# A change to a kernel

A Trainium2 kernel in Tile. Each change is traced through the code before it is run; then its result is given, and at the end why.

## The inputs

The reference program's inputs, by name, type and shape:

~~~text
L0_attn_x: float32 [1, 4096, 256]
L0_attn_Wq: float32 [256, 256]
L0_attn_bq: float32 [256]
L0_attn_Wk: float32 [256, 256]
L0_attn_bk: float32 [256]
L0_attn_Wv: float32 [256, 256]
L0_attn_bv: float32 [256]
L0_attn_Wo: float32 [256, 256]
L0_attn_bo: float32 [256]
L0_attn_dp_w1: float32 [256, 128]
L0_attn_dp_b1: float32 [128]
L0_attn_ln_g: float32 [128]
L0_attn_ln_b: float32 [128]
L0_attn_dp_w2: float32 [128, 1]
L0_attn_dp_b2: float32 [1]
L0_attn_g_w1: float32 [1, 16]
L0_attn_g_b1: float32 [16]
L0_attn_g_w2: float32 [16, 1]
L0_attn_g_b2: float32 [1]
L0_ffn_w_shared_in: float32 [256, 512]
L0_ffn_w_shared_out: float32 [256, 256]
L0_ffn_w1_shared: float32 [256, 512]
L0_ffn_w2: float32 [8, 256, 256]
L0_ffn_w_gate: float32 [256, 8]
L0_ffn_gate_bias: float32 [8]
L0_c: float32 [1, 256]
L0_wmod: float32 [256, 1536]
L1_attn_Wq: float32 [256, 256]
L1_attn_Wk: float32 [256, 256]
L1_attn_Wv: float32 [256, 256]
L1_attn_Wb: float32 [256, 4]
L1_attn_Wgamma: float32 [256, 4]
L1_attn_rot_logit: float32 [4]
L1_attn_conv_q: float32 [256, 4]
L1_attn_conv_k: float32 [256, 4]
L1_attn_conv_v: float32 [256, 4]
L1_attn_o_norm_w: float32 [64]
L1_attn_Wo: float32 [256, 256]
L1_attn_frac_conv_w: float32 [4, 256, 2]
L1_attn_frac_gate_w: float32 [256, 1]
L1_attn_frac_gate_b: float32 [1]
L1_attn_mixer_norm_w: float32 [256]
L1_ffn_weight_q: int8 [256, 256]
L1_ffn_weight_scale: float32 [256]
L1_ffn_bias: float32 [256]
L1_c: float32 [1, 256]
L1_wmod: float32 [256, 1536]
~~~

## The kernel

This version passes the check below. Parts that the changes do not touch are left out, as marked.

~~~python
from contextlib import ExitStack
import concourse.bass as bass
import concourse.tile as tile
from concourse import mybir
from concourse._compat import with_exitstack
F32 = mybir.dt.float32
F32R = mybir.dt.float32r
BF16 = mybir.dt.bfloat16
I8 = mybir.dt.int8
I32 = mybir.dt.int32
AF = mybir.ActivationFunctionType
ALU = mybir.AluOpType
AX = mybir.AxisListType
PSUM = bass.MemoryType.PSUM
P = 128
S = 4096
C = 256
NT = S // P
NB = S // 512
MASKED = -1e30
LN_EPS = 1e-5
V_N = 16 * 17 + 15
AHEAD = 4
HIGH = -4096
ROUND = 12582912.0
K_ID = 0
K_ONE = K_ID + P
K_RANK = K_ONE + 1
K_N = K_RANK + 8
C_QK = 0
C_KQ = C_QK + P
C_N = C_KQ + P
D_INC = 0
D_CH = D_INC + P
D_EYE = D_CH + 4
D_N = D_EYE + 16 * 32
LEAD = 26
RATE = 14 / 15
KEPT = 9
def _constants():
# ... lines 41 to 60 left out
    trig = np.concatenate([np.cos(ang), np.sin(ang)], axis=1).astype(f)
    return {"const_k": k, "const_causal": causal, "const_delta": delta, "const_trig": trig}
def _straightest(low, high):
    path, n = [float(low[0])], len(low) - 1
    while len(path) <= n:
        x, y = len(path) - 1, path[-1]
        least, most, at_least, at_most = -1e9, 1e9, n, n
        for z in range(x + 1, n + 1):
            a, b = (low[z] - y) / (z - x), (high[z] - y) / (z - x)
            if a > most:
                at, slope = at_most, most
                break
            if b < least:
                at, slope = at_least, least
                break
            if a >= least:
                least, at_least = a, z
            if b <= most:
                most, at_most = b, z
        else:
            at, slope = at_least, max(least, 0.0)
        path += [y + slope * (w - x) for w in range(x + 1, at + 1)]
    return path
class _Net:
    def __init__(self, ctx, tc, a, out):
        self.ctx, self.tc, self.nc, self.a, self.out = ctx, tc, tc.nc, a, out
        self.n = 0
    def t(self, pool, shape, tag, dt=F32, bufs=None):
        self.n += 1
        more = {} if bufs is None else {"bufs": bufs}
        return pool.tile(shape, dt, tag=tag, name=f"{tag}_{self.n}", **more)
    def rows(self, pool, vec, n, tag):
        t = self.t(pool, [P, n], tag)
        self.nc.sync.dma_start(out=t, in_=vec.partition_broadcast(P))
        return t
    def cols(self, pool, vec, n, tag):
        t = self.t(pool, [P, n], tag)
        self.nc.sync.dma_start(out=t, in_=vec.rearrange("(k p) -> p k", p=P))
        return t
    def weight(self, pool, w, n, tag):
        t = self.t(pool, [P, 2, n], tag)
        self.nc.sync.dma_start(out=t, in_=w.rearrange("(k p) n -> p k n", p=P))
        return t
    def power(self, pool, src, n, tag):
        r = self.t(pool, [P, n], tag)
        self.nc.gpsimd.tensor_tensor(r, src, self.mhalf[:, 0:n], ALU.pow)
        return r
    def normed(self, pool, x, tag):
        nc = self.nc
# ... lines 110 to 121 left out
    def transposed(self, psum, tag, src, outs, scale, bias):
        nc = self.nc
        for k in range(2):
            ps = self.t(psum, [P, 512], tag)
            for s in range(4):
                nc.tensor.transpose(
                    ps[:, s * P : (s + 1) * P], src[:, s, k * P : (k + 1) * P], self.ident
                )
            nc.scalar.activation(
                outs[k], ps, AF.Identity, bias=bias[:, k : k + 1], scale=scale[:, k : k + 1]
            )
    def mm(self, out, lhsT, rhs, start=True, skip=False):
        self.tc.keep_in_program_order(
            self.nc.tensor.matmul(out, lhsT, rhs, start=start, stop=True, skip_group_check=skip)
        )
    def setup(self):
        nc, a = self.nc, self.a
        self.const = cp = self.ctx.enter_context(self.tc.tile_pool(name="const", bufs=1))
        self.k = self.t(cp, [P, K_N], "k")
        nc.sync.dma_start(out=self.k, in_=a["const_k"])
        self.ident = self.k[:, K_ID : K_ID + P]
        self.identb = self.t(cp, [P, P], "identb", BF16)
        nc.vector.tensor_copy(self.identb, self.ident)
        self.mhalf = self.t(cp, [P, 8], "mhalf")
        nc.vector.memset(self.mhalf, -0.5)
        with self.tc.tile_pool(name="modw", bufs=2) as wp, self.tc.tile_pool(
# ... lines 148 to 150 left out
    def modulation(self, layer, wp, pp):
# ... lines 152 to 161 left out
        ps = self.t(pp, [P, 8], "pc")
        for n, part in enumerate((0, 1, 3, 4)):
            for ch in range(2):
                for k in range(2):
# ... lines 166 to 177 left out
        for part, name in ((2, "ga"), (5, "gb"), (3, "sbr"), (4, "cbr")):
            if layer == 0 and part in (3, 4):
                continue
            pr = self.t(pp, [P, C], "pr")
# ... lines 182 to 188 left out
            elif name == "cbr":
                nc.vector.tensor_scalar(row, pr, 1.0, None, ALU.add)
            else:
                g = self.t(wp, [P, C], "g")
                nc.vector.tensor_copy(g, pr)
# ... lines 194 to 200 left out
            m[name] = row
        return m
    def attention(self):
        nc, tc, a = self.nc, self.tc, self.a
        ap_ = self.ctx_attn
        self.vall = self.t(ap_, [P, NT, V_N], "vall")
        self.kts = [[self.t(ap_, [P, S], f"kt{i}{p}", F32R) for p in range(2)] for i in range(2)]
        for pair in self.kts:
            for kt in pair:
                nc.gpsimd.memset(kt.bitcast(F32), 1.0)
        nc.gpsimd.memset(self.vall, 1.0)
        dp = self.ctx.enter_context(tc.tile_pool(name="halves", bufs=1, space=bass.MemoryType.DRAM))
        self.kd = self.t(dp, [3 * C, S], "kd")
        self.qd = self.t(dp, [3 * C, S], "qd")
        causal = self.t(ap_, [P, C_N], "causal", BF16)
        nc.gpsimd.dma_start(out=causal, in_=a["const_causal"])
        self.masks = []
        for at in (C_QK, C_KQ):
            four = self.t(ap_, [P, 4, P], f"mask{at}", BF16)
            nc.vector.tensor_copy(four, causal[:, at : at + P].unsqueeze(1).to_broadcast([P, 4, P]))
            self.masks.append(four)
        self.mxs = [self.t(ap_, [P, 4, 4, 2 + NB], f"mx{i}") for i in range(2)]
        for m in self.mxs:
            nc.gpsimd.memset(m, MASKED)
        steps = [(0, T) for T in range(4)]
        for g in range(3):
            steps += [(g, 7), (g + 1, 0), (g, 6), (g + 1, 1), (g, 5), (g, 4), (g + 1, 2), (g + 1, 3)]
        self.steps = steps + [(3, T) for T in (7, 6, 5, 4)]
        with ExitStack() as c:
            e = c.enter_context
            self.qp = e(tc.tile_pool(name="q", bufs=AHEAD))
            self.rowp = e(tc.tile_pool(name="rowp", bufs=2))
            self.ps_m = e(tc.tile_pool(name="ps_m", bufs=2, space=PSUM))
            self.order_maxima()
            self.attn_inputs()
            self.pexp = e(tc.tile_pool(name="pexp", bufs=10))
            self.small = e(tc.tile_pool(name="asmall", bufs=2))
            self.ps_e = e(tc.tile_pool(name="ps_e", bufs=3, space=PSUM))
            self.ps_o = e(tc.tile_pool(name="ps_o", bufs=1, space=PSUM))
            self.interleave()
    def order_maxima(self):
        steps = self.steps
        self.halves_of = [2 * (4 * T + 3) for _, T in steps]
        order = []
        for k, n in enumerate(self.halves_of):
            order += [(k, False)] * 3 + ([(k - 1, True)] if k else []) + [(k, False)] * (n - 3)
        order.append((len(steps) - 1, True))
        self.order = order
        self.need = [order.index((k, True)) + 1 for k in range(len(steps))]
        self.first = [order.index((k, False)) for k in range(len(steps))] + [len(order)]
        self.streams, self.q, self.done = {}, {}, 0
    def ahead(self, upto):
        while self.done < upto:
            k, _ = self.order[self.done]
            if k not in self.streams:
                self.streams[k] = iter(self.maxima(*self.steps[k], k))
            next(self.streams[k])()
            self.done += 1
    def interleave(self):
        steps, need, first, order, ahead = self.steps, self.need, self.first, self.order, self.ahead
        start = [sum(self.halves_of[:k]) for k in range(len(steps) + 1)]
        last = {g: max(i for i, step in enumerate(steps) if step[0] == g) for g, _ in steps}
        low, high = [self.done] * (start[-1] + 1), [len(order)] * (start[-1] + 1)
        for k in range(len(steps)):
            for at in range(max(start[k] - 4, 0), len(low)):
                low[at] = max(low[at], need[k])
            for at in range(start[k], start[k + 1] + 1):
                loaded = k + AHEAD - (k > 0 and at < start[k] + 4)
                high[at] = min(high[at], first[min(loaded, len(steps))])
        pace = _straightest(low, [max(h, l) for h, l in zip(high, low)])
        self.load_keys(1)
        values, tail = None, None
        for i, (g, T) in enumerate(steps):
            if i and i + AHEAD - 1 < len(steps):
                self.load_queries(*steps[i + AHEAD - 1])
            for of, at in last.items():
                if at == i - 1 and of + 2 < 4:
                    self.load_keys(of + 2)
            ahead(need[i])
            for n, (logits, made) in enumerate(self.weighted(g, T)):
                for half in range(2):
                    logits[half]()
                    ahead(round(pace[start[i] + 2 * n + half + 1]))
                    if half and tail is not None:
                        tail()
                        tail = None
                    if values is not None:
                        tail = values(half) or tail
                values = made
        values(0)
        values(1)()
    def load_keys(self, g, b=None):
        cols = slice(0, S) if b is None else slice(512 * b, 512 * (b + 1))
        for h in range(4):
            pair, par = divmod(h, 2)
            r = 48 * (4 * g + h)
            self.nc.sync.dma_start(
                out=self.kts[g % 2][pair][64 * par : 64 * par + 48, cols].bitcast(F32),
                in_=self.kd[r : r + 48, cols],
            )
    def load_queries(self, g, T):
        cols = slice(512 * T, 512 * (T + 1))
        qs = [self.t(self.qp, [P, 512], f"q{pair}", F32R) for pair in range(2)]
        for h in range(4):
            pair, par = divmod(h, 2)
            r = 48 * (4 * g + h)
            self.nc.sync.dma_start(
                out=qs[pair][64 * par : 64 * par + 48, :].bitcast(F32), in_=self.qd[r : r + 48, cols]
            )
        self.q[g, T] = qs
    def attn_inputs(self):
        nc, tc, a = self.nc, self.tc, self.a
        m = self.mods[0]
        gate = self.t(self.ctx_attn, [P, NT], "gate")
        with tc.tile_pool(name="aw", bufs=1) as wp, tc.tile_pool(name="ain", bufs=2) as ip, tc.tile_pool(
            name="aps", bufs=4, space=PSUM
        ) as pp:
# ... lines 318 to 343 left out
            for b in range(NB):
                x4 = self.t(ip, [P, 4, C], "x4")
                nc.sync.dma_start(out=x4, in_=xs[:, 4 * b : 4 * b + 4, :])
                self.normed(ip, x4, "a")
                cols = slice(512 * b, 512 * (b + 1))
                hT = self.t(ip, [P, 2, 512], "hT")
                self.transposed(pp, "ps", x4, [hT[:, k, :] for k in range(2)], m["ca"], m["sa"])
# ... lines 351 to 369 left out
                for s2 in range(2):
# ... lines 371 to 377 left out
                    for s in range(2):
                        nc.vector.tensor_tensor(
                            self.values(4 * b + 2 * s2 + s),
                            ps[:, s, :].rearrange("p (h d) -> p h d", d=16),
                            bv.rearrange("p (h d) -> p h d", d=16),
# ... lines 383 to 398 left out
                pd = self.t(pp, [16, 512], "ps")
                nc.tensor.matmul(pd, w2b, gel, start=True, stop=True)
                g16 = self.t(ip, [16, 512], "g16", bufs=1)
                nc.scalar.activation(g16, pd, AF.Gelu, bias=gbias, scale=gw1)
                pg = self.t(pp, [P, 4], "ps")
                for s in range(4):
                    nc.tensor.matmul(
                        pg[:, s : s + 1], g16[:, s * P : (s + 1) * P], gw2, start=True, stop=True
                    )
                nc.vector.tensor_copy(glog[:, 4 * b : 4 * b + 4], pg)
                if 1 <= b <= AHEAD:
                    self.load_queries(*self.steps[b - 1])
                self.ahead(min(self.first[min(b, AHEAD)], self.first[AHEAD] * b // (NB - 1)))
            nc.scalar.activation(gate, glog, AF.Tanh, bias=gb2)
            for n in range(NT):
                v = self.values(n)
                nc.gpsimd.tensor_scalar(v, v, gate[:, n : n + 1], 1.0, ALU.mult, ALU.mult)
    def values(self, n):
        return self.vall[:, n, 0 : 16 * 17].rearrange("p (h d) -> p h d", d=17)[:, :, 0:16]
    def maxima(self, g, T, k):
        nc = self.nc
        kts, qs = self.kts[g % 2], self.q[g, T]
        mx = self.mxs[k % 2]
        pieces = []
        def add(pair, tiles, reduced, masked=False):
            ps = []
            def piece():
                ps.append(self.t(self.ps_m, [P, 2, 512], "m"))
                if masked:
                    for par in range(2):
                        self.mm(
                            ps[0][:, par, :], self.identb, self.masks[0].rearrange("p s k -> p (s k)"), skip=True
                        )
                for s, at, lo, w in tiles:
                    for par in range(2):
                        rows = slice(64 * par, 64 * par + 48)
                        self.mm(
                            ps[0][:, par, at : at + w],
                            qs[pair][rows, s * P : (s + 1) * P],
                            kts[pair][rows, lo : lo + w],
                            start=not masked,
                            skip=masked,
                        )
                reduced(ps[0])
            pieces.append(piece)
        def largest(pair, s, at, w, col):
            def reduced(ps):
                nc.vector.tensor_reduce(
                    mx[:, 2 * pair : 2 * pair + 2, s, col], ps[:, :, at : at + w], AX.X, ALU.max
                )
            return reduced
        def diagonal(pair):
            def reduced(ps):
                nc.vector.tensor_reduce(
                    mx[:, 2 * pair : 2 * pair + 2, :, 0],
                    ps.rearrange("p h (s k) -> p h s k", k=P),
                    AX.X,
                    ALU.max,
                )
            return reduced
        for pair in range(2):
            add(pair, [(s, P * s, 512 * T + P * s, P) for s in range(4)], diagonal(pair), masked=True)
            def both(ps, pair=pair):
                largest(pair, 1, 0, P, 1)(ps)
                largest(pair, 3, P, 3 * P, 1)(ps)
# ... lines 464 to 469 left out
        def halves():
            nm = self.t(self.rowp, [P, 4, 4], "nm")
            nc.vector.tensor_reduce(nm, mx[:, :, :, 0 : 2 + T], AX.X, ALU.max, negate=True)
            hi = pad[:, :, :, 0].rearrange("p s h -> p h s")
            nc.vector.tensor_scalar(hi.bitcast(I32), nm.bitcast(I32), HIGH, None, ALU.bitwise_and)
            nc.vector.tensor_tensor(pad[:, :, :, 1].rearrange("p s h -> p h s"), nm, hi, ALU.subtract)
        last = pieces[-1]
        pieces[-1] = lambda: (last(), halves())
        def queries():
            ps = self.t(self.ps_m, [P, 2, 512], "m")
            for s in range(4):
                self.mm(ps[0:8, 0, s * P : (s + 1) * P], pad[:, s].rearrange("p h z -> p (h z)"), self.ident)
            rows = self.t(self.rowp, [8, 512], "mrow")
            nc.scalar.copy(rows, ps[0:8, 0, :])
            for h in range(4):
                pair, par = divmod(h, 2)
                nc.sync.dma_start(
                    out=qs[pair][64 * par + 48 : 64 * par + 50, :].bitcast(F32), in_=rows[2 * h : 2 * h + 2, :]
                )
        pieces.append(queries)
        return pieces
    def weighted(self, g, T):
        nc = self.nc
        kts, qs = self.kts[g % 2], self.q.pop((g, T))
        po = self.t(self.ps_o, [P, 512], "o")
        units = [((j, 0, 512),) for j in range(4 * T)]
        units.append(tuple((4 * T + r, P * r, P) for r in range(4)))
        units.append(((4 * T, P, 384), (4 * T + 2, 384, P)))
        units.append(((4 * T + 1, 256, 256),))
        def times_values(n, es, half):
            parts, at = [], 0
            for j, lo, w in units[n]:
                parts.append((j, lo, w, at))
                at += w
            if len(parts) == 1:
                j, lo, w, at = parts[0]
                parts = [(j, lo, w // 2, at), (j, lo + w // 2, w // 2, at + w // 2)]
            some = parts[: len(parts) // 2] if half == 0 else parts[len(parts) // 2 :]
            for i, (j, lo, w, at) in enumerate(some):
                for h in range(4):
                    head = 17 * (4 * g + h)
                    self.mm(
                        po[32 * h : 32 * h + 32, lo : lo + w],
                        self.vall[:, j, head : head + 32],
                        es[h][:, at : at + w],
                        start=(n == 0 and i == 0 and half == 0),
                        skip=True,
                    )
            if half == 0 or n + 1 < len(units):
                return None
            ot = self.t(self.small, [P, 512], "ot")
            nc.scalar.copy(ot, po)
            return lambda: self.divided(g, T, ot)
        def logits(n, es, pair):
            masked = n == 4 * T
            pss = [self.t(self.ps_e, [P, 512], "e") for _ in range(2)]
            if masked:
                for ps in pss:
                    self.mm(ps, self.identb, self.masks[1].rearrange("p s k -> p (s k)"), skip=True)
            at = 0
            for j, lo, w in units[n]:
                for par, ps in enumerate(pss):
                    rows = slice(64 * par, 64 * par + 50)
                    self.mm(
                        ps[:, at : at + w],
                        kts[pair][rows, j * P : (j + 1) * P],
                        qs[pair][rows, lo : lo + w],
                        start=not masked,
                        skip=masked,
                    )
                at += w
            for ps in pss:
                e = self.t(self.pexp, [P, 512], "e")
                nc.scalar.activation(e[:, 0:at], ps[:, 0:at], AF.Exp)
                es.append(e)
        for n in range(len(units)):
            es = []
            yield (
                [lambda n=n, es=es, pair=pair: logits(n, es, pair) for pair in range(2)],
                lambda half, n=n, es=es: times_values(n, es, half),
            )
    def divided(self, g, T, ot):
        nc = self.nc
        ps = self.t(self.ps_m, [P, 2, 512], "m")
        pt = ps[:, 0, :].rearrange("p (s h d) -> p s h d", h=4, d=32)
        for s in range(4):
            self.tc.keep_in_program_order(
                nc.tensor.transpose(pt[:, s].rearrange("p h d -> p (h d)"), ot[:, s * P : (s + 1) * P], self.ident)
            )
        rec = self.t(self.small, [P, 4, 4], "rec")
        nc.vector.reciprocal(rec, pt[:, :, :, 16])
        nc.vector.tensor_tensor(
            self.o[:, 4 * T : 4 * T + 4, 64 * g : 64 * (g + 1)].rearrange("p s (h d) -> p s h d", d=16),
            pt[:, :, :, 0:16],
            rec.unsqueeze(3).to_broadcast([P, 4, 4, 16]),
            ALU.mult,
        )
    def mixture(self):
        nc, tc = self.nc, self.tc
        with ExitStack() as c:
            e = c.enter_context
            self.mw = e(tc.tile_pool(name="mw", bufs=1))
            self.ms = e(tc.tile_pool(name="ms", bufs=2))
            self.pa = e(tc.tile_pool(name="mpa", bufs=4, space=PSUM))
            self.pb = e(tc.tile_pool(name="mpb", bufs=4, space=PSUM))
# ... lines 575 to 577 left out
            for b in range(NB):
                ahead = self.before_experts(b + 1) if b + 1 < NB else []
                slots = [0, 0, 1, 2, 3, 5, 7, 7, 9, 10, 10, 11, 12, 13, 14, 15, 16, 17]
                for n, f in enumerate(self.experts(b)):
                    f()
                    while ahead and slots[-len(ahead)] <= n:
                        ahead.pop(0)()
    def halves(self, full, high, low, ordered=True):
        nc = self.nc
        cut = self.t(self.ms, [P, 512], "cut")
        ins = nc.vector.tensor_scalar(cut.bitcast(I32), full.bitcast(I32), HIGH, None, ALU.bitwise_and)
        if ordered:
            self.dv(ins)
        nc.scalar.copy(high, cut)
        nc.gpsimd.tensor_tensor(low, full, cut, ALU.subtract)
    def mixture_weights(self):
# ... lines 594 to 597 left out
        def load(b):
            nc.sync.dma_start(out=self.x[:, 4 * b : 4 * b + 4, :], in_=xs[:, 4 * b : 4 * b + 4, :])
# ... lines 600 to 610 left out
        for name, tag in (("L0_ffn_w_shared_in", "wsi"), ("L0_ffn_w1_shared", "w1s")):
# ... lines 612 to 614 left out
            for k in range(2):
                self.halves(full[:, k], t[:, 0, k], t[:, 1, k], ordered=False)
            w["in"].append(t)
        w["so"] = self.weight(wp, a["L0_ffn_w_shared_out"], C, "wso")
        nc.gpsimd.tensor_tensor(
# ... lines 620 to 623 left out
        for k in range(2):
            for e in range(0, 8, 2):
                es = slice(e, e + 2)
                full = self.t(self.ms, [P, 2, C], "w2f")
                nc.sync.dma_start(
                    out=full,
                    in_=a["L0_ffn_w2"][es, k * P : (k + 1) * P, :].rearrange("e p c -> p e c"),
                )
                nc.vector.tensor_tensor(full, full, gb2, ALU.mult)
                parts = (full, w["2"][:, 0, k, es], w["2"][:, 1, k, es])
                self.halves(*(t.rearrange("p e c -> p (e c)") for t in parts), ordered=False)
        for b in range(1, NB):
            load(b)
    def before_experts(self, b):
# ... lines 638 to 644 left out
        wd = self.t(sp, [P, 4, 8], "wd")
        self.hidden = (hid0, hid1, wd) if b == 0 else self.hidden
        self.following = (hid0, hid1, wd)
        st = self.t(sp, [P, 4, 6], "st")
# ... lines 649 to 652 left out
        def biased(b):
            if b < NB:
                x4 = self.x[:, 4 * b : 4 * b + 4, :]
                nc.gpsimd.tensor_tensor(x4, x4, w["bo"].unsqueeze(1).to_broadcast([P, 4, C]), ALU.add)
        def attended(k):
            ps = self.t(self.pa, [P, 512], "a")
            for s in range(4):
                self.tp(ps[:, s * P : (s + 1) * P], self.o[:, 4 * b + s, k * P : (k + 1) * P], self.ident)
            nc.scalar.copy(oT[:, k, :], ps)
            if k == 0 and b == 0:
                biased(0)
        def projected(half):
            ps = self.t(self.pa, [P, 2, C], "a")
            for s2 in range(2):
                s = 2 * half + s2
                for k in range(2):
                    self.mma(ps[:, s2, :], oT[:, k, s * P : (s + 1) * P], w["o"][:, k, :], k, 2)
            xh = x4[:, 2 * half : 2 * half + 2, :]
            self.dv(nc.vector.tensor_tensor(xh, ps, xh, ALU.add))
            for s in (2 * half, 2 * half + 1):
                self.dv(nc.vector.bn_stats(st[:, s, :], x4[:, s, :]))
        def statistics():
            for s in range(4):
                self.dv(nc.vector.bn_aggr(mv[:, s, :], st[:, s, :]))
            ve = self.t(sp, [P, 4], "ve")
            self.dv(nc.vector.tensor_scalar(ve, mv[:, :, 1], LN_EPS, None, ALU.add))
            nc.gpsimd.tensor_tensor(rs, ve, self.mhalf[:, 0:4], ALU.pow)
            biased(b + 1)
        def applied():
            self.dv(nc.vector.scalar_tensor_tensor(nm, mv[:, :, 0], -1.0, rs, ALU.mult, ALU.mult))
            for s in range(4):
                nc.scalar.activation(
                    xn[:, s, :], x4[:, s, :], AF.Identity, bias=nm[:, s : s + 1], scale=rs[:, s : s + 1]
                )
        def by_channel(k):
            ps = self.t(self.pa, [P, 512], "a")
            for s in range(4):
                self.tp(ps[:, s * P : (s + 1) * P], xn[:, s, k * P : (k + 1) * P], self.ident)
            nc.scalar.activation(
                hT[:, k, :], ps, AF.Identity, bias=m["sb"][:, k : k + 1], scale=m["cb"][:, k : k + 1]
            )
            self.halves(hT[:, k], hs[:, 0, k], hs[:, 1, k])
        def wide(t):
            return t.unsqueeze(2).to_broadcast([P, 4, 8])
        def gate():
            pg = self.t(self.pa, [P, 4, 8], "a")
# ... lines 699 to 708 left out
            ex = self.t(sp, [P, 4, 8], "ex")
            nc.scalar.activation(ex, lg, AF.Exp)
            self.ex = ex
        def chosen():
# ... lines 713 to 720 left out
            for n in range(2):
# ... lines 722 to 725 left out
                self.dv(nc.vector.tensor_tensor(one, one, rank, ALU.mult))
                first = self.t(sp, [P, 4], f"first{n}")
                self.dv(nc.vector.tensor_reduce(first, one, AX.X, ALU.max))
                self.dv(nc.vector.tensor_tensor(one, one, wide(first), ALU.is_equal))
                if n == 0:
                    left = self.t(sp, [P, 4, 8], "left")
                    self.dv(nc.vector.scalar_tensor_tensor(left, one, -2.0, pr, ALU.mult, ALU.add))
                    picked = one
                else:
                    self.dv(nc.vector.tensor_tensor(picked, picked, one, ALU.add))
            self.dv(nc.vector.tensor_tensor(wd, pr, picked, ALU.mult))
        sums = {}
        def hidden(i, hc, second):
            sums[second] = ps = self.t(self.pa, [P, 512], "a")
            cols = slice(second * C + hc * P, second * C + (hc + 1) * P)
            products = [(k, wi, hi) for k in range(2) for wi, hi in ((0, 0), (0, 1), (1, 0))]
            for n, (k, wi, hi) in enumerate(products):
                self.mma(ps, w["in"][i][:, wi, k, cols], hs[:, hi, k, :], n, len(products))
            if not second:
                return
            sl = self.t(sp, [P, 512], "sl")
            nc.scalar.activation(sl, sums[0], AF.Silu)
            if i == 0:
                self.dv(nc.vector.tensor_tensor(hid0[:, hc, :], ps, sl, ALU.mult))
                return
            self.dv(nc.vector.tensor_tensor(sl, ps, sl, ALU.mult))
            self.halves(sl, hid1[:, 0, hc], hid1[:, 1, hc])
# ... lines 753 to 774 left out
        def shared(x, rows):
            ps = self.t(self.pb, [P, C], "b")
            for k in range(2):
                self.mma(ps, hid0[:, k, rows], w["so"][:, k, :], k, 2)
            self.dv(nc.vector.tensor_tensor(x, ps, x, ALU.add))
# ... lines 780 to 801 left out
    def layer1(self):
        nc, tc, a = self.nc, self.tc, self.a
        with ExitStack() as c:
            e = c.enter_context
            self.wp = wp = e(tc.tile_pool(name="lw", bufs=1))
            self.sp = e(tc.tile_pool(name="ls", bufs=2))
            self.kept = e(tc.tile_pool(name="lk", bufs=KEPT))
            self.dp = e(tc.tile_pool(name="ld", bufs=2, space=bass.MemoryType.DRAM))
            self.pf = e(tc.tile_pool(name="lf", bufs=4, space=PSUM))
            self.pw = e(tc.tile_pool(name="lpw", bufs=1, space=PSUM))
# ... lines 812 to 823 left out
            def alone(b):
                while self.solved < b + 1:
                    next(front, None)
                    self.solving()
# ... lines 828 to 831 left out
            for at in back:
# ... lines 833 to 835 left out
                while ahead >= 1.0:
                    next(front, None)
                    ahead -= 1.0
    def stream(self, parts):
        waiting = []
        def later(n, f, quiet=False):
            waiting.append([n, f, quiet])
        def due(step):
            for w in waiting:
                w[0] -= step
            while any(w[0] <= 0 for w in waiting):
                w = next(w for w in waiting if w[0] <= 0)
                waiting.remove(w)
                w[1]()
                if not w[2]:
                    yield None
        for at in parts(later):
            yield at
            yield from due(1)
        while waiting:
            yield from due(1)
    def layer1_weights(self):
# ... lines 858 to 865 left out
        for src, lo, hi in (("Wb", 0, 4), ("Wgamma", 4, 8), ("frac_gate_w", 8, 9)):
# ... lines 867 to 907 left out
        for half in range(2):
# ... lines 909 to 956 left out
        def statistics(ss):
            for s in ss:
                self.dv(nc.vector.bn_stats(st[:, s, :], x4[:, s, :]))
            for s in ss:
                self.dv(nc.vector.bn_aggr(mv[:, s, :], st[:, s, :]))
        def roots():
            ve = self.t(sp, [P, 4], "nve")
            self.dv(nc.vector.tensor_scalar(ve, mv[:, :, 1], LN_EPS, None, ALU.add))
            nc.gpsimd.tensor_tensor(rs, ve, self.mhalf[:, 0:4], ALU.pow)
        def apply():
            self.dv(nc.vector.scalar_tensor_tensor(nm, mv[:, :, 0], -1.0, rs, ALU.mult, ALU.mult))
            self.xn = xn = self.t(sp, [P, 4, C], "nxn", bufs=1)
            for s in range(4):
                nc.scalar.activation(
                    xn[:, s, :], x4[:, s, :], AF.Identity, bias=nm[:, s : s + 1], scale=rs[:, s : s + 1]
                )
        return [lambda: statistics((0, 1)), lambda: statistics((2, 3)), roots, apply]
    def tp(self, out, src, ident):
        self.tc.keep_in_program_order(self.nc.tensor.transpose(out, src, ident))
    def dv(self, ins):
        self.tc.keep_in_program_order(ins)
    def mma(self, out, lhsT, rhs, k, n):
        self.tc.keep_in_program_order(
            self.nc.tensor.matmul(out, lhsT, rhs, start=(k == 0), stop=(k == n - 1))
        )
# ... lines 982 to 1024 left out
        for par in range(2):
# ... lines 1026 to 1058 left out
        by = [self.t(sp, [P, 8, 32, 2], f"by{z}", bufs=1) for z in range(2)]
# ... lines 1060 to 1075 left out
        def turned():
            t = self.t(sp, [P, 8, 64], "turned", bufs=1)
            self.dv(
                nc.vector.tensor_tensor(t[:, :, 0:32], by[0][:, :, :, 0], by[1][:, :, :, 1], ALU.subtract)
            )
            self.dv(nc.vector.tensor_tensor(t[:, :, 32:64], by[1][:, :, :, 0], by[0][:, :, :, 1], ALU.add))
            self.dv(nc.vector.tensor_tensor(rot8, rot8, t, ALU.add))
            kept["sq"] = t
            nc.scalar.activation(t, rot8, AF.Square)
# ... lines 1085 to 1131 left out
        def mixed():
            self.dv(nc.vector.scalar_tensor_tensor(mixer, mixer, rg, w["gmw"], ALU.mult, ALU.mult))
            x = self.x[:, 4 * b + s, :]
            nc.gpsimd.tensor_tensor(x, mixer, x, ALU.add)
# ... lines 1136 to 1142 left out
        ps = [self.t(self.pf, [P, 2, 2, P], "f") for _ in range(2)]
# ... lines 1144 to 1156 left out
    def products(self, n, later):
# ... lines 1158 to 1161 left out
        ps = [self.t(self.pf, [P, 2, P], "f") for _ in range(2)]
        for pair in range(2):
# ... lines 1164 to 1166 left out
        L = self.t(sp, [P, 4, P], "L", bufs=1)
        for par in range(2):
# ... lines 1169 to 1178 left out
    def solve(self, b, later):
        nc, sp, w, Ls = self.nc, self.sp, self.w, self.Ls
        T = self.t(sp, [P, 16, 32], "T", bufs=1)
        nc.scalar.copy(T.rearrange("p m r -> p (m r)"), w["masks"][:, D_EYE:])
        def column(j):
# ... lines 1184 to 1194 left out
            self.dv(nc.vector.tensor_tensor(below, below, step[:, 0:m, 0:n], ALU.subtract))
        def last():
            column(30)
            dU = self.t(self.dp, [4, 4, 4, 32, 32], "dU")
# ... lines 1199 to 1210 left out
        def begin():
            self.columns = [lambda j=j: column(j) for j in range(30)] + [last]
        later(8, begin, quiet=True)
    def solving(self, n=2):
        for f in self.columns[:n]:
            f()
        self.columns = self.columns[n:]
# ... lines 1218 to 1238 left out
    def from_inverse(self, n):
        nc, kept = self.nc, self.tiles[n]
        U = self.U[n % 6]
        ps = self.t(self.pf, [P, 4, P], "f")
# ... lines 1243 to 1303 left out
        ps = [self.t(self.pf, [P, 2, P], "f") for _ in range(2)]
        for pair in range(2):
# ... lines 1306 to 1311 left out
        for par, ps in enumerate(ps):
# ... lines 1313 to 1317 left out
        po = self.t(self.pw, [P, 2, 512], "o")
# ... lines 1319 to 1358 left out
    def normed_outputs(self, n):
        nc, kept = self.nc, self.tiles[n]
        o = kept["o"]
        self.dv(
            nc.vector.tensor_tensor(
                o.rearrange("p (a b) d -> p b a d", b=2),
                kept.pop("po")[:, :, 0:128].rearrange("p b (a d) -> p b a d", d=64),
                kept.pop("ro").rearrange("p (a b) -> p b a", b=2).unsqueeze(3).to_broadcast([P, 2, 2, 64]),
                ALU.mult,
            )
        )
    def outputs_by_channel(self, n):
        nc, kept = self.nc, self.tiles[n]
        ps = self.t(self.pf, [P, 2, P], "f")
        for k in range(2):
            self.tp(ps[:, k, :], kept["o"][:, 2 * k : 2 * k + 2, :].rearrange("p h d -> p (h d)"), self.ident)
        oT = self.t(self.sp, [P, 2, P], "oT")
        nc.scalar.copy(oT, ps)
        kept["oT"] = oT
    def projected(self, n):
        kept = self.tiles[n]
        kept["px"] = ps = self.t(self.pf, [P, C], "f")
        for k in range(2):
            self.mma(ps, kept["oT"][:, k, :], self.w["o"][:, k, :], k, 2)
    def added(self, n):
        nc, sp, kept = self.nc, self.sp, self.tiles[n]
        x = self.x[:, n, :]
        self.dv(nc.vector.tensor_tensor(x, kept.pop("px"), x, ALU.add))
        st = self.t(sp, [P, 6], "yst")
        kept["mv"] = mv = self.t(sp, [P, 2], "ymv")
        self.dv(nc.vector.bn_stats(st, x))
        self.dv(nc.vector.bn_aggr(mv, st))
        ve = self.t(sp, [P, 1], "yve")
        nc.gpsimd.tensor_scalar(ve, mv[:, 1:2], LN_EPS, None, ALU.add)
        kept["rs"] = self.power(sp, ve, 1, "yrs")
    def moved(self, n):
        nc, sp, kept, m = self.nc, self.sp, self.tiles[n], self.mods[1]
        x = self.x[:, n, :]
        kept["y"] = y = self.t(sp, [P, C], "y", bufs=1)
        mean = kept.pop("mv")[:, 0:1]
        self.dv(nc.vector.scalar_tensor_tensor(y, x, mean, m["cbr"], ALU.subtract, ALU.mult))
        self.dv(nc.vector.scalar_tensor_tensor(y, y, kept.pop("rs"), m["sbr"], ALU.mult, ALU.add))
        nc.gpsimd.tensor_tensor(x, x, self.w["bgo"], ALU.add)
        am = self.t(sp, [P, 1], "am")
        self.dv(nc.vector.tensor_reduce(am, y, AX.X, ALU.max, apply_absolute_value=True))
        kept["xs"] = xs = self.t(sp, [P, 1], "xs", bufs=3)
        self.dv(nc.vector.tensor_scalar(xs, am, 1e-6, 1.0 / 127.0, ALU.max, ALU.mult))
    def rounded(self, n):
        nc, sp, kept = self.nc, self.sp, self.tiles[n]
        y = kept.pop("y")
        rq = self.t(sp, [P, 1], "rq")
        self.dv(nc.vector.reciprocal(rq, kept["xs"]))
        self.dv(nc.vector.tensor_scalar(y, y, rq, -128.0, ALU.mult, ALU.max))
        self.dv(nc.vector.tensor_scalar(y, y, 127.0, ROUND, ALU.min, ALU.add))
        kept["xq"] = xq = self.t(sp, [P, C], "xq", BF16)
        self.dv(nc.vector.tensor_scalar(xq, y, ROUND, None, ALU.subtract))
    def rounded_by_channel(self, n):
        nc, kept = self.nc, self.tiles[n]
        ps = self.t(self.pf, [P, 2, P], "f", BF16)
        for k in range(2):
            self.tp(ps[:, k, :], kept["xq"][:, k * P : (k + 1) * P], self.identb)
        kept["xT"] = xT = self.t(self.sp, [P, 2, P], "xT", BF16)
        nc.scalar.copy(xT, ps)
    def multiplied(self, n):
        kept = self.tiles[n]
        kept["pz"] = ps = self.t(self.pf, [P, C], "f")
        for k in range(2):
            self.mma(ps, kept["xT"][:, k, :], self.w["qT"][:, k, :], k, 2)
    def stored(self, n):
        nc, kept = self.nc, self.tiles.pop(n)
        x = self.x[:, n, :]
        z = self.t(self.sp, [P, C], "z", bufs=1)
        self.dv(
            nc.vector.scalar_tensor_tensor(z, kept["pz"], kept["xs"], self.w["wsg"], ALU.mult, ALU.mult)
        )
        nc.gpsimd.tensor_tensor(x, x, z, ALU.add)
        nc.sync.dma_start(out=self.out.rearrange("o (n p) c -> n p (o c)", p=P)[n], in_=x)
@with_exitstack
def two_layers(ctx: ExitStack, tc: tile.TileContext, a: dict, out: bass.AP):
    net = _Net(ctx, tc, a, out)
    net.setup()
    with tc.tile_pool(name="heads", bufs=1) as hp:
        net.o = net.t(hp, [P, NT, C], "o")
        with tc.tile_pool(name="attn", bufs=1) as ap_:
            net.ctx_attn = ap_
            net.attention()
        xp = ctx.enter_context(tc.tile_pool(name="x", bufs=1, side="right"))
        net.x = net.t(xp, [P, NT, C], "x")
        net.mixture()
    net.layer1()
_OUTS = [((1, S, C), "float32")]
def kernel(**inputs):
# ... lines 1451 to 1456 left out
    for name, v in given.items():
# ... lines 1458 to 1461 left out
        args[name] = nc.dram_tensor(
# ... lines 1463 to 1465 left out
    out = nc.dram_tensor("out_0_dram", shape, mybir.dt.from_np(_np.dtype(dtype)), kind="ExternalOutput").ap()
# ... lines 1467 to 1471 left out
~~~

## The check

Each version is built for the chip and then run in the instruction-level simulator with its race detector on. The run must end, and the outputs must be finite and agree with the reference within bounds. A version can fail by a data race, a semaphore race, a deadlock, NaN or inf, wrong values, a read of memory that it has not written, or a refusal by the build. The simulator fills memory that was never written with NaN and refuses most reads of bytes that still belong to an earlier tile. Tile gives a tile its slot at its first write; tiles of one tag take their slots in the order in which the code first writes them, while other ready work may be reordered; a deadlock over slots is found when the kernel is built.

## Change 1, to the kernel above

~~~diff
--- before.py
+++ after.py
@@ -233,7 +233,7 @@
             self.ps_m = e(tc.tile_pool(name="ps_m", bufs=2, space=PSUM))
             self.order_maxima()
             self.attn_inputs()
-            self.pexp = e(tc.tile_pool(name="pexp", bufs=10))
+            self.pexp = e(tc.tile_pool(name="pexp", bufs=13))
             self.small = e(tc.tile_pool(name="asmall", bufs=2))
             self.ps_e = e(tc.tile_pool(name="ps_e", bufs=3, space=PSUM))
             self.ps_o = e(tc.tile_pool(name="ps_o", bufs=1, space=PSUM))
@@ -248,7 +248,7 @@
         self.order = order
         self.need = [order.index((k, True)) + 1 for k in range(len(steps))]
         self.first = [order.index((k, False)) for k in range(len(steps))] + [len(order)]
-        self.streams, self.q, self.done = {}, {}, 0
+        self.streams, self.q, self.done, self.strip = {}, {}, 0, 1
     def ahead(self, upto):
         while self.done < upto:
             k, _ = self.order[self.done]
@@ -269,7 +269,8 @@
                 high[at] = min(high[at], first[min(loaded, len(steps))])
         pace = _straightest(low, [max(h, l) for h, l in zip(high, low)])
         self.load_keys(1)
-        values, tail = None, None
+        ready, coming, credit, tails, made = [], [], 0.0, [], 0
+        self.strip = 1
         for i, (g, T) in enumerate(steps):
             if i and i + AHEAD - 1 < len(steps):
                 self.load_queries(*steps[i + AHEAD - 1])
@@ -277,18 +278,49 @@
                 if at == i - 1 and of + 2 < 4:
                     self.load_keys(of + 2)
             ahead(need[i])
-            for n, (logits, made) in enumerate(self.weighted(g, T)):
-                for half in range(2):
-                    logits[half]()
-                    ahead(round(pace[start[i] + 2 * n + half + 1]))
-                    if half and tail is not None:
-                        tail()
-                        tail = None
-                    if values is not None:
-                        tail = values(half) or tail
-                values = made
-        values(0)
-        values(1)()
+            for n, (logits, values) in enumerate(self.weighted(g, T)):
+                for h in range(4):
+                    logits(h)
+                    credit += len(values) / 4
+                    made += 1
+                    if h == 3:
+                        coming += values
+                    if made % 3:
+                        continue
+                    ahead(round(pace[start[i] + 2 * n + (h + 1) // 2]))
+                    for _ in range(len(tails)):
+                        tails.pop(0)()
+                    n_now = min(len(ready), int(credit))
+                    credit -= n_now
+                    tails += self.times_values(ready[:n_now])
+                    ready, coming = ready[n_now:] + coming, []
+        for f in tails + self.times_values(ready + coming):
+            f()
+    def times_values(self, some):
+        tails = []
+        while some:
+            step, j, lo, at, es, first, last = some.pop(0)
+            g, T = step
+            w = P
+            if first:
+                self.po = self.t(self.ps_o, [P, 512], "o")
+            po = self.po
+            while not last and some and some[0][0] is step and some[0][1:4] == (j, lo + w, at + w):
+                w, last = w + P, some.pop(0)[6]
+            for h in range(4):
+                head = 17 * (4 * g + h)
+                self.mm(
+                    po[32 * h : 32 * h + 32, lo : lo + w],
+                    self.vall[:, j, head : head + 32],
+                    es[h][:, at : at + w],
+                    start=first,
+                    skip=True,
+                )
+            if last:
+                ot = self.t(self.small, [P, 512], "ot")
+                self.nc.scalar.copy(ot, po)
+                tails.append(lambda g=g, T=T, ot=ot: self.divided(g, T, ot))
+        return tails
     def load_keys(self, g, b=None):
         cols = slice(0, S) if b is None else slice(512 * b, 512 * (b + 1))
         for h in range(4):
@@ -429,8 +461,9 @@
                         self.mm(
                             ps[0][:, par, :], self.identb, self.masks[0].rearrange("p s k -> p (s k)"), skip=True
                         )
+                strips = (1 - self.strip, self.strip)
                 for s, at, lo, w in tiles:
-                    for par in range(2):
+                    for par in strips:
                         rows = slice(64 * par, 64 * par + 48)
                         self.mm(
                             ps[0][:, par, at : at + w],
@@ -491,63 +524,48 @@
     def weighted(self, g, T):
         nc = self.nc
         kts, qs = self.kts[g % 2], self.q.pop((g, T))
-        po = self.t(self.ps_o, [P, 512], "o")
+        step = (g, T)
         units = [((j, 0, 512),) for j in range(4 * T)]
         units.append(tuple((4 * T + r, P * r, P) for r in range(4)))
         units.append(((4 * T, P, 384), (4 * T + 2, 384, P)))
         units.append(((4 * T + 1, 256, 256),))
-        def times_values(n, es, half):
-            parts, at = [], 0
-            for j, lo, w in units[n]:
-                parts.append((j, lo, w, at))
-                at += w
-            if len(parts) == 1:
-                j, lo, w, at = parts[0]
-                parts = [(j, lo, w // 2, at), (j, lo + w // 2, w // 2, at + w // 2)]
-            some = parts[: len(parts) // 2] if half == 0 else parts[len(parts) // 2 :]
-            for i, (j, lo, w, at) in enumerate(some):
-                for h in range(4):
-                    head = 17 * (4 * g + h)
-                    self.mm(
-                        po[32 * h : 32 * h + 32, lo : lo + w],
-                        self.vall[:, j, head : head + 32],
-                        es[h][:, at : at + w],
-                        start=(n == 0 and i == 0 and half == 0),
-                        skip=True,
-                    )
-            if half == 0 or n + 1 < len(units):
-                return None
-            ot = self.t(self.small, [P, 512], "ot")
-            nc.scalar.copy(ot, po)
-            return lambda: self.divided(g, T, ot)
-        def logits(n, es, pair):
+        pss = {}
+        def logits(n, es, h):
             masked = n == 4 * T
-            pss = [self.t(self.ps_e, [P, 512], "e") for _ in range(2)]
-            if masked:
-                for ps in pss:
-                    self.mm(ps, self.identb, self.masks[1].rearrange("p s k -> p (s k)"), skip=True)
+            if h % 2 == 0 or not masked:
+                for h2 in (h, h + 1)[: 1 + masked]:
+                    pss[h2] = self.t(self.ps_e, [P, 512], "e")
+                    if masked:
+                        self.mm(
+                            pss[h2], self.identb, self.masks[1].rearrange("p s k -> p (s k)"), skip=True
+                        )
+            pair, par = divmod(h, 2)
+            rows = slice(64 * par, 64 * par + 50)
+            ps = pss.pop(h)
             at = 0
             for j, lo, w in units[n]:
-                for par, ps in enumerate(pss):
-                    rows = slice(64 * par, 64 * par + 50)
-                    self.mm(
-                        ps[:, at : at + w],
-                        kts[pair][rows, j * P : (j + 1) * P],
-                        qs[pair][rows, lo : lo + w],
-                        start=not masked,
-                        skip=masked,
-                    )
+                self.mm(
+                    ps[:, at : at + w],
+                    kts[pair][rows, j * P : (j + 1) * P],
+                    qs[pair][rows, lo : lo + w],
+                    start=not masked,
+                    skip=masked,
+                )
                 at += w
-            for ps in pss:
-                e = self.t(self.pexp, [P, 512], "e")
-                nc.scalar.activation(e[:, 0:at], ps[:, 0:at], AF.Exp)
-                es.append(e)
-        for n in range(len(units)):
-            es = []
-            yield (
-                [lambda n=n, es=es, pair=pair: logits(n, es, pair) for pair in range(2)],
-                lambda half, n=n, es=es: times_values(n, es, half),
-            )
+            self.strip = par
+            e = self.t(self.pexp, [P, 512], "e")
+            nc.scalar.activation(e[:, 0:at], ps[:, 0:at], AF.Exp)
+            es.append(e)
+        for n, unit in enumerate(units):
+            es, values, at = [], [], 0
+            for j, lo, w in unit:
+                for q in range(0, w, P):
+                    first = n == 0 and at == 0
+                    values.append((step, j, lo + q, at, es, first, False))
+                    at += P
+            if n + 1 == len(units):
+                values[-1] = (*values[-1][:6], True)
+            yield lambda h, n=n, es=es: logits(n, es, h), values
     def divided(self, g, T, ot):
         nc = self.nc
         ps = self.t(self.ps_m, [P, 2, 512], "m")
~~~

### Trace

1. Hunks in order.
- `pexp` pool: tag "e" goes from 10 to 13 slots of [128,512] fp32, 2 KiB per partition each.
- `order_maxima` and `interleave` set `self.strip = 1`.
- `interleave`: logits are issued one head at a time; value products are queued in `coming`/`ready` and released every third head by `credit`; `tails` holds the `divided` calls.
- New `times_values`: allocates `po` (ps_o, 1 slot) on `first`, merges neighbouring 128-column items, writes `po[32h:32h+32, lo:lo+w]`, and copies to `ot` on `last`.
- `maxima.piece`: order of `par` follows `self.strip`.
- `weighted`: ps_e tiles allocated per head, two at once when masked; items are 7-tuples `(step, j, lo+q, at, es, first, last)`.

2. SBUF growth is 3 × 2 KiB = 6 KiB per partition. The largest printed residents in this phase: `o` 32768 B, `vall` 32·287·4 = 36736 B, `kts` 65536 B, q 4·2·2048 = 16384 B, pexp 26624 B, `ot` and `mrow` 8192 B, about 186 KB of about 208 KiB. The modulation rows in `const` are in left-out lines, so the full total cannot be formed. PSUM stays 4 + 3 + 1 = 8 banks.

3. ps_e allocation. Unmasked: `(h, h+1)[:1]` gives one tile, popped at once. Masked: h=0 makes `pss[0]`, `pss[1]`, each first written by the mask matmul with start; h=1 skips allocation and pops `pss[1]`. Two live tiles in 3 slots; each is released by its Exp, which needs only a pexp slot. The unmasked two-part unit starts twice in one bank, on columns 0:384 and 384:512, and neither part accumulates, so the cleared bits cost nothing.

4. Do the strips alter the maxima? `par` selects the bank `ps[0][:, par, ...]` and its rows together, so either order writes the same values. `self.strip` exists before `attn_inputs` calls `ahead`.

5. `pace` index: at most `start[i] + 2(N-1) + 2 = start[i+1]`, within `start[-1]+1` entries. `ahead(need[i])` still precedes `weighted`.

6. First step, T=0, item counts 4, 4, 2. made=3: credit 3, `ready` empty. made=4: `coming` = A0..A3. made=6: credit 6, n_now 0, `ready` = A. made=9: credit 8.5, n_now 4, A runs, credit 4.5, `ready` = B. made=12: credit 6, n_now 4, B runs, credit 2, `ready` = C (appended at h=3 before the test). Step (0,1) unit D: made=15, credit 5, C runs, credit 3; `last` copies `po`. made=18: credit 6, tails run, `ready` = D. made=21: credit 9, D runs, credit 5. made=24: credit 8, E runs, credit 4, `ready` = F. made=27: credit 7, F runs, credit 3. Items enter `coming` only at h=3, so `es` always holds four tiles when read.

7. The PSUM start flag. `first` is true only for item `n == 0 and at == 0`. For T=0, A0 has j=0, lo=0, w=128 and does not merge, since A1 has j=1. The Trainium skill, page "PSUM — Partial Sum Buffer", states that a start clears the written-bits of the whole bank on the quadrants written, and a later matmul overwrites where the bit is clear. Each h writes its own quadrant with start, so A1..A3 overwrite fresh columns and B, C accumulate. For T≥1 a split of unit 0 across two releases behaves the same way. Merged width is at most 512: merging needs the same j with contiguous `lo` and `at`. `some[0][0] is step` compares the one tuple made per `weighted` call.

8. Can pexp deadlock? The tile with index t (1-based `made`) takes a slot before the values released at the check following it. TensorE runs in program order through `keep_in_program_order`, but the Exp is on ScalarE; a blocked Exp holds a ps_e slot, and TensorE can move on until ps_e is full. Count live tiles in code order. Unit with heads 4u+1..4u+4 enters `ready` at the first multiple of 3 at or above 4u+4 and runs at the next check, given credit. Worst case: 4u+4 ≡ 1 mod 3, as D (13..16): ready at 18, runs at 21, so tiles 13..21 are live, 9 tiles. With enough credit 13 suffices.

9. Does credit suffice? Credit equals items accrued minus items run. Accrued items not yet run are `ready`, `coming`, and the partial share of the current unit, all non-negative. Hence credit ≥ len(`ready`) at every check: at made=15 credit 5 against 2, at made=24 credit 8 against 4. All values are multiples of 0.5, exact in float. So `n_now = len(ready)` always, units are never split, and the peak of 9 live tiles stands under 13.

10. The single `po` slot. The next step's `first` item may run in the same `times_values` call as the previous `last`? Checks come every 3 heads and units end every 4, so `ready` holds at most one unit. In the final flush, total heads are 4 × Σ(4T+3) = 4 × 4 × 136 = 2176, 2176 mod 3 = 1. At made=2175 `ready` receives nothing new beyond the unit ended at 2172, which was moved at 2172 and run at 2175. The flush runs the last unit, in `coming`, with `last` set. New `po` waits for `nc.scalar.copy(ot, po)`, traced right after the last matmul; that copy needs an `ot` slot of 2, whose earlier holder was read by `divided`, run one check later. No cycle arises.

11. `divided` takes a ps_m tile "m" and fully traces its reads; pieces from `ahead` do likewise, so 2 slots rotate in code order. Every tail runs: `tails` is drained each check and in the final loop.

12. Query and key lifetimes. Delayed values read only `vall` and `es`, not `qs` or `kts`. `load_queries(steps[i+3])` at the start of step i reuses the slot of step i-1, whose logits are all traced. `high` keeps maxima of unloaded steps back: within step k > 0, index `at` < start[k]+4 allows up to step k+2, later k+3, loaded at the start of step k. At the boundary `start[k+1]` the smaller limit `first[k+4]` holds from both sides. `mxs[k % 2]` order follows `self.order`, unchanged by pace.

13. Row tiles in one bank. Heads alternate rows 0:50 and 64:114 in different ps_e tiles, and tiles live together lie in different banks. The masked case writes a full-array mask matmul, then a row tile, into one tile: for `pss[1]` the h=0 matmuls lie between; for `pss[0]` the mask of `pss[1]` lies between. In `maxima` with `strips = (1, 0)` (strip 0), the mask of par 1 is directly followed by the row-64 matmul into the same bank. The PSUM page measured collisions for different row tiles of one tiling mode; a full-array write overlaps the rows of the tile, and the Trainium skill, page "TensorE: Matmul & The Clock Gate", states matmuls start and end in program order. Masked pieces are the first of a step and can meet strip 0.

14. Weighing. No certain fault appears: slots suffice, flags are right, indices are in range. The riskiest new access is the mask-then-row-tile write into one ps_m bank under `strips = (1, 0)`, closed because a full-array mask and a row tile are not of one tiling mode; SBUF space is the second, unformed risk. The forecast is a pass.

Verdict before the run: it passes the check (chance of passing: 82 in 100).

### Result

The version passed the check.

## Why change 1 passed

A near version deadlocked:

~~~text
DeadlockException: Deadlock detected!
Tile q0_537_2330 (needed by I-2332, InstDMACopy from kernel.py::340) is waiting for a slot of tag 'q0' of pool 'q' (bufs=4); all of that tag's slots are held by q0_182_761, q0_235_1002, q0_283_1212, q0_457_2020.
Tile q1_538_2331 (needed by I-2334, InstDMACopy from kernel.py::340) is waiting for a slot of tag 'q1' of pool 'q' (bufs=4); all of that tag's slots are held by q1_183_762, q1_236_1003, q1_284_1213, q1_458_2021.
[cut]
~~~

From that version to this one:

~~~diff
--- before.py
+++ after.py
@@ -234,5 +234,5 @@
             self.order_maxima()
             self.attn_inputs()
-            self.pexp = e(tc.tile_pool(name="pexp", bufs=16))
+            self.pexp = e(tc.tile_pool(name="pexp", bufs=13))
             self.small = e(tc.tile_pool(name="asmall", bufs=2))
             self.ps_e = e(tc.tile_pool(name="ps_e", bufs=3, space=PSUM))
@@ -291,9 +291,8 @@
                     for _ in range(len(tails)):
                         tails.pop(0)()
-                    some = ready[: int(credit)]
-                    credit -= len(some)
-                    tails += self.times_values(some)
-                    ready = ready[len(some) :] + coming
-                    coming = []
+                    n_now = min(len(ready), int(credit))
+                    credit -= n_now
+                    tails += self.times_values(ready[:n_now])
+                    ready, coming = ready[n_now:] + coming, []
         for f in tails + self.times_values(ready + coming):
             f()
~~~

The change moves the value products several heads behind their Exp, so it holds only if each "e" tile of `pexp` gets its last reader soon. The deciding rule comes from the code: `times_values` empties its argument with `some.pop(0)`. This version fixes the count first, `n_now = min(len(ready), int(credit))`, passes the copy `ready[:n_now]`, and drops those items with `ready[n_now:]`. A unit then runs once, and at most 9 "e" tiles are live (heads 13 to 21), under 13 slots.

The near version computed `ready[len(some) :]` after the call, when `len(some)` was 0. Nothing left `ready`, so the final `self.times_values(ready + coming)` read all 2176 "e" tiles, and none could give up its slot before then. Once `pexp` was full the next Exp stalled, `ps_e` filled, and TensorE, kept in program order, could not finish the logits that read the query tiles.

The message shows the far end of that chain: q0_537_2330 and q1_538_2331 wait for a slot of pool 'q' (bufs=4). The printed part does not name tag "e", so the link is likely, and the four holders are likely steps 1 to 4. The same `load_queries` and `bufs=AHEAD` stand in the passing kernel, where `values = made` replaced each unit after one use, so the logits kept moving and freed the q slots.

The trace in hindsight. The forecast was right. Steps 8 and 9 decided it: 9 live "e" tiles against 13 slots, with credit always covering `ready`. One statement in step 13 is false, as told below; the other steps stand. The trace used `n_now` correctly but never noted that `some.pop(0)` empties the list, which is what that line guards against. Step 2 could not form the SBUF total because of left-out lines; the build settles that it fits. Step 13's "Masked pieces are the first of a step" is false for the second pair: `for pair in range(2):` in `maxima` adds one masked piece per pair, and that of pair 1 comes after that of pair 0. The forecast does not rest on it. The pass settles the mask-then-row-tile write under `strips = (1, 0)` for the simulator only; on the chip it is not run.

To carry over. When a change defers a tile's readers through a Python queue, check that each item leaves the queue exactly once, taking lengths before any helper that pops its argument, and count live tiles against `bufs`. A slot deadlock reported on one tag may start at another tag whose last reader has slipped to the end.
